# two-layer masked graph attention with layer normalisation and residual, over batches

A Trainium2 kernel in raw Bass, and a series of changes to it. Each change is traced through the code, then its result is given.

Batches are taken in pairs, and each pair passes through four phases: two layers for each of two parities. The sync engine loads inputs and stores outputs, and the scalar engine also issues a few DMAs. The tensor engine projects, scores and applies the attention in three passes over hi and lo parts of each operand, while the scalar and vector engines evacuate PSUM and, together with GPSIMD, split operands, mask, normalise and add the residual. Every engine but the sync engine runs its own `slot` program with two slots peeled at each end of a loop over pairs, and buffers per parity let neighbouring slots overlap. Semaphores with counts computed from pair and phase, such as `s.done(NS, i + 1)`, order producers against their readers.

## The inputs

The reference program's inputs, by name, type and shape:

~~~text
x: float32 [32, 256, 384]
adj: float32 [32, 256, 256]
L0_gnn_W_left: float32 [2, 384, 384]
L0_gnn_W_right: float32 [2, 384, 384]
L0_gnn_W_lin: float32 [2, 384, 384]
L0_gnn_b_lin: float32 [2, 384]
L0_gnn_ln_a: float32 [2, 384]
L0_gnn_ln_b: float32 [2, 384]
~~~

## The kernel

This version passes the check below.

~~~python
from contextlib import ExitStack
import concourse.bass as bass
from concourse import mybir
F32 = mybir.dt.float32
F32R = mybir.dt.float32r
ALU = mybir.AluOpType
ACT = mybir.ActivationFunctionType
P = 128
PAIR = 2
PHASES = 4
LN_EPS = 1e-3
SUM_EPS = 1e-10
OUT_EPS = 1e-5
PASSES = (("hi", "hi"), ("lo", "hi"), ("hi", "lo"))
class Slot:
    def __init__(self, pair, phase):
        self.pair, self.phase = pair, phase
        self.parity = phase % PAIR
        self.layer = phase // PAIR
        self.batch = pair * PAIR + self.parity
    @staticmethod
    def count(n):
        if isinstance(n, int):
            return max(n, 0)
        assert n.min_val > 0
        return n
    def shift(self, d):
        return Slot(self.pair + (self.phase + d) // PHASES, (self.phase + d) % PHASES)
    def done(self, per_slot, k):
        n = self.pair * (PHASES * per_slot) + (self.phase * per_slot + k)
        return self.count(n)
    def done_batch(self, per_batch, k):
        n = self.pair * (PAIR * per_batch) + (self.parity * per_batch + k)
        return self.count(n)
    def done_own(self, per, k):
        n = self.pair * per + k
        return self.count(n)
def build(nc, x, adj, w_left, w_right, w_lin, b_lin, ln_a, ln_b, out):
    B, S, H = x.shape
    L = w_left.shape[0]
    NS, NH = S // P, H // P
    assert S == 2 * P and H == 3 * P and L == 2 and B % PAIR == 0
    PAIRS = B // PAIR
    TEMPER = float(H) ** 0.5
    SCORES = 3 * P
    HL = H + 2
    TILE = 32
    QUARTERS = P // TILE
    DDOF = (H / (H - 1.0)) ** 0.5
    with ExitStack() as ctx:
        def sb(name, shape, dt=F32):
            return ctx.enter_context(nc.sbuf_tensor(name, shape, dt))
        def bank(name, shape):
            return ctx.enter_context(nc.psum_tensor(name, shape, F32))
        def sem(name):
            return ctx.enter_context(nc.semaphore(name))
        def parts(name, shape):
            return {"hi": sb(name + "_hi", shape, F32R), "lo": sb(name + "_lo", shape, F32R)}
        wr = parts("wr", [P, L, NH, H])
        wl = parts("wl", [P, L, NH, H])
        wt = parts("wt", [P, L, NH, H])
        w_stage = sb("w_stage", [P, 3, NH, H])
        b_row = sb("b_row", [P, L, H])
        a_row = sb("a_row", [P, H])
        c_row = sb("c_row", [P, H])
        a_col = sb("a_col", [P, NH])
        c_col = sb("c_col", [P, NH])
        ident = sb("ident", [P, P])
        later = sb("later", [P, NS, P])
        not_later = sb("not_later", [P, NS, P])
        half = sb("half", [P, NS])
        neg_half = sb("neg_half", [P, NS])
        x_tiles = sb("x_tiles", [P, PAIR, NH, S])
        x_t = sb("x_t", [P, PAIR, NH, S])
        x_res = sb("x_res", [P, PAIR, NS, H])
        adj_stage = sb("adj_stage", [P, PAIR, NS, S])
        adj_tiles = sb("adj_tiles", [P, PAIR, NS, S])
        mask = sb("mask", [P, PAIR, NS, SCORES])
        adj_t = sb("adj_t", [P, PAIR, NS, S])
        ht = parts("ht", [P, PAIR, NH, S])
        hl = parts("hl", [P, PAIR, NS, HL])
        y = sb("y", [P, PAIR, NS, H])
        h_full = sb("h_full", [P, NH, S])
        g = parts("g", [P, NH, 2 * S])
        hl_full = sb("hl_full", [P, NS, H])
        masked = sb("masked", [P, NS, SCORES])
        expd = sb("expd", [P, NS, S])
        p_full = sb("p_full", [P, NS, S])
        pt = parts("pt", [P, NS, S])
        z = sb("z", [P, NS, H])
        stats = sb("stats", [P, NS, 6])
        moments = sb("moments", [P, NS, 2])
        sum_eps = sb("sum_eps", [P, NS])
        std = sb("std", [P, NS])
        denom = sb("denom", [P, NS])
        inv_std = sb("inv_std", [P, NS])
        shift = sb("shift", [P, NS])
        out_stats = sb("out_stats", [P, NS, 6])
        out_moments = sb("out_moments", [P, NS, 2])
        out_var = sb("out_var", [P, PAIR, NS])
        out_inv = sb("out_inv", [P, PAIR, NS])
        out_mean = sb("out_mean", [P, PAIR, NS])
        out_shift = sb("out_shift", [P, PAIR, NS])
        proj = [bank(f"proj{c}", [P, 2 * S]) for c in range(NH)]
        score = [bank(f"score{j}", [P, 2 * S]) for j in range(NS)]
        ctx_ps = bank("ctx_ps", [P, NS, 2 * S])
        tr = bank("tr", [P, 2 * S])
        tr_bank = [tr[:, 0:S], ctx_ps[:, 0, 0:S], ctx_ps[:, 1, 0:S]]
        lin_bank = [[score[1][:, 0:H], ctx_ps[:, 0, 0:H], ctx_ps[:, 1, 0:H]], [proj[c][:, 0:H] for c in range(NH)]]
        w_loaded = [[sem(f"w{l}{n}_loaded") for n in ("right", "left", "lin")] for l in range(L)]
        rows_loaded = sem("rows_loaded")
        x_loaded = [sem(f"x_loaded{p}") for p in range(PAIR)]
        adj_loaded = [sem(f"adj_loaded{p}") for p in range(PAIR)]
        adj_tiles_loaded = [sem(f"adj_tiles_loaded{p}") for p in range(PAIR)]
        x_res_loaded = [sem(f"x_res_loaded{p}") for p in range(PAIR)]
        stored = [sem(f"stored{p}") for p in range(PAIR)]
        stored_half = sem("stored_half")
        last_y = sem("last_y")
        last_half_ready = sem("last_half_ready")
        consts_ready = sem("consts_ready")
        ident_filled = sem("ident_filled")
        ones_ready = sem("ones_ready")
        wt_done = sem("wt_done")
        wt_hi_ready = sem("wt_hi_ready")
        wt_lo_ready = sem("wt_lo_ready")
        w_hi_ready = sem("w_hi_ready")
        w_lo_ready = sem("w_lo_ready")
        ht_hi_ready = sem("ht_hi_ready")
        ht_lo_ready = sem("ht_lo_ready")
        g_done = sem("g_done")
        g_hi_ready = sem("g_hi_ready")
        g_lo_ready = sem("g_lo_ready")
        hl_done = sem("hl_done")
        hl_full_ready = sem("hl_full_ready")
        hl_hi_ready = sem("hl_hi_ready")
        hl_lo_ready = sem("hl_lo_ready")
        score_done = sem("score_done")
        masked_ready = sem("masked_ready")
        summed_ready = sem("summed_ready")
        exp_ready = sem("exp_ready")
        p_full_ready = sem("p_full_ready")
        p_hi_ready = sem("p_hi_ready")
        p_lo_ready = sem("p_lo_ready")
        ctx_done = sem("ctx_done")
        stats_ready = sem("stats_ready")
        sum_ready = sem("sum_ready")
        moments_ready = sem("moments_ready")
        std_ready = sem("std_ready")
        denom_ready = sem("denom_ready")
        inv_ready = sem("inv_ready")
        shift_ready = sem("shift_ready")
        normed_ready = sem("normed_ready")
        x_t_ready = sem("x_t_ready")
        adj_t_ready = sem("adj_t_ready")
        mask_ready = sem("mask_ready")
        transposed = sem("transposed")
        h_full_ready = sem("h_full_ready")
        weighted_ready = sem("weighted_ready")
        scaled_ready = sem("scaled_ready")
        rectified_ready = sem("rectified_ready")
        resid_ready = sem("resid_ready")
        out_stats_ready = sem("out_stats_ready")
        out_moments_ready = sem("out_moments_ready")
        out_var_ready = sem("out_var_ready")
        out_inv_ready = sem("out_inv_ready")
        out_shift_ready = sem("out_shift_ready")
        out_ready = sem("out_ready")
        def element(dram, b):
            size = dram.shape[1] * dram.shape[2]
            flat = dram.rearrange("b s h -> (b s h)")[bass.ds(b * size, size)]
            return flat.rearrange("(n p h) -> p n h", p=P, h=dram.shape[2])
        def tiles(dram, b, to, quarter):
            size = dram.shape[1] * dram.shape[2]
            flat = dram.rearrange("b s h -> (b s h)")[bass.ds(b * size, size)]
            rows = flat.rearrange("(t r k q c) -> q r k t c", r=TILE, q=QUARTERS, c=TILE, k=dram.shape[2] // P)
            return (to[quarter * TILE:(quarter + 1) * TILE].rearrange("r k (t c) -> r k t c", c=TILE),
                    rows[quarter])
        def ahead(eng, dram, b, *counts):
            for value in (b * (dram.shape[1] * dram.shape[2] * 4), *counts):
                if not isinstance(value, int):
                    eng.to_reg(value)
        block = ctx.enter_context(nc.Block())
        def run_slots(eng, slot, first, last):
            first()
            for phase in (0, 1):
                slot(Slot(0, phase), at_start=(phase == 0), at_end=False)
            with eng.Fori(0, PAIRS - 1) as pair:
                for phase in (2, 3):
                    slot(Slot(pair, phase), at_start=False, at_end=False)
                for phase in (0, 1):
                    slot(Slot(pair + 1, phase), at_start=False, at_end=False)
            for phase in (2, 3):
                slot(Slot(PAIRS - 1, phase), at_start=False, at_end=(phase == 3))
            last()
        LAST = Slot(PAIRS - 1, PHASES - 1)
        @block.sync
        def _(sp):
            def load_x(b, p, quarters=range(QUARTERS)):
                for quarter in quarters:
                    sp.dma_start(*tiles(x, b, x_tiles[:, p], quarter)).then_inc(x_loaded[p], 16)
            def load_adj(b, p):
                for quarter in range(QUARTERS):
                    sp.dma_start(*tiles(adj, b, adj_tiles[:, p], quarter)).then_inc(adj_tiles_loaded[p], 16)
                sp.dma_start(adj_stage[:, p], element(adj, b)).then_inc(adj_loaded[p], 16)
            def load_w(l, n, w):
                sp.dma_start(w_stage[:, n], w[l].rearrange("(k p) h -> p k h", p=P)).then_inc(w_loaded[l][n], 16)
            def first():
                load_x(0, 0, range(NS))
                load_w(0, 1, w_left)
                load_w(0, 2, w_lin)
                load_adj(0, 0)
                load_x(1, 1)
                load_adj(1, 1)
                for l in range(L):
                    sp.dma_start(b_row[:, l, :], b_lin[l].partition_broadcast(P)).then_inc(rows_loaded, 16)
                sp.dma_start(a_col[:, :], ln_a[0].rearrange("(k p) -> p k", p=P),
                             allow_slow_non_contiguous=True).then_inc(rows_loaded, 16)
                sp.dma_start(c_col[:, :], ln_b[0].rearrange("(k p) -> p k", p=P),
                             allow_slow_non_contiguous=True).then_inc(rows_loaded, 16)
                sp.dma_start(a_row[:, :], ln_a[1].partition_broadcast(P)).then_inc(rows_loaded, 16)
                sp.dma_start(c_row[:, :], ln_b[1].partition_broadcast(P)).then_inc(rows_loaded, 16)
                for n, w in enumerate((w_right, w_left)):
                    sp.wait_ge(w_lo_ready, (n + 1) * NH)
                    load_w(1, n, w)
                sp.wait_ge(wt_done, NH)
                load_w(1, 2, w_lin)
            def store(s):
                ahead(sp, out, s.batch, s.done_batch(NS, NS))
                sp.wait_ge(out_ready, s.done_batch(NS, NS))
                sp.dma_start(element(out, s.batch), y[:, s.parity]).then_inc(stored[s.parity], 16)
            def load_residual(s):
                ahead(sp, x, s.batch, s.done_own(16, 0))
                sp.wait_ge(stored[s.parity], s.done_own(16, 0))
                sp.dma_start(x_res[:, s.parity], element(x, s.batch)).then_inc(x_res_loaded[s.parity], 16)
            def load_next(s):
                ahead(sp, x, s.batch + PAIR, s.done_batch(1, 1))
                ahead(sp, adj, s.batch + PAIR)
                sp.wait_ge(x_t_ready, s.done_batch(1, 1))
                sp.wait_ge(mask_ready, s.done_batch(1, 1))
                load_x(s.batch + PAIR, s.parity)
                load_adj(s.batch + PAIR, s.parity)
            first()
            for phase in (0, 1):
                load_next(Slot(0, phase))
                load_residual(Slot(0, phase))
            with sp.Fori(0, PAIRS - 2) as pair:
                for phase in (0, 1):
                    load_next(Slot(pair + 1, phase))
                    store(Slot(pair, phase))
                    load_residual(Slot(pair + 1, phase))
            for phase in (0, 1):
                store(Slot(PAIRS - 2, phase))
                load_residual(Slot(PAIRS - 1, phase))
            store(LAST.shift(-1))
            sp.wait_ge(last_half_ready, 1)
            sp.dma_start(out[LAST.batch, P:S], y[:, LAST.parity, 1]).then_inc(stored_half, 16)
            sp.wait_ge(stored[0], 16 * PAIRS)
            sp.wait_ge(stored[1], 16 * (PAIRS - 1))
            sp.wait_ge(stored_half, 2 * 16)
        @block.tensor
        def _(pe):
            def transpose_lin(l, blocks):
                pe.wait_ge(w_loaded[l][2], 16)
                for k in blocks:
                    if l == 0:
                        pass
                    elif k < NS:
                        pe.wait_ge(hl_full_ready, k + 1)
                    else:
                        pe.wait_ge(g_lo_ready, k + 1)
                    for o in range(NH):
                        last = nc.tensor.transpose(lin_bank[l][k][:, o * P:(o + 1) * P],
                                                   w_stage[:, 2, o, k * P:(k + 1) * P], ident[:, :])
                    last.then_inc(wt_done, 1)
            def transpose_z(s):
                pe.wait_ge(normed_ready, s.shift(-2).done(NS, NS))
                pe.wait_ge(h_full_ready, s.done_batch(NH, 1 - NH))
                for k in range(NH):
                    for i in range(NS):
                        last = nc.tensor.transpose(tr_bank[k][:, i * P:(i + 1) * P],
                                                   z[:, i, k * P:(k + 1) * P], ident[:, :])
                    last.then_inc(transposed, 1)
            def project(s, c):
                if c < NS:
                    pe.wait_ge(hl_full_ready, s.done(NS, c + 1 - NS))
                if s.phase == 1 and isinstance(s.pair, int):
                    pe.wait_ge(wt_lo_ready, NH + c + 1)
                for w, at in ((wr, 0), (wl, S)):
                    for k in range(NH):
                        for n, (a, b) in enumerate(PASSES):
                            if c == 0 and at == 0 and n == 0:
                                pe.wait_ge(ht_hi_ready, s.done(NH, k + 1))
                            if c == 0 and n < 2:
                                part_ready = w_hi_ready if a == "hi" else w_lo_ready
                                pe.wait_ge(part_ready, (2 * s.layer + at // S) * NH + k + 1)
                            if c == 0 and at == 0 and n == 2:
                                pe.wait_ge(ht_lo_ready, s.done(NH, k + 1))
                            last = nc.tensor.matmul(proj[c][:, at:at + S],
                                                    w[a][:, s.layer, k, c * P:(c + 1) * P],
                                                    ht[b][:, s.parity, k, :],
                                                    start=(k == 0 and n == 0), stop=(k == NH - 1 and n == 2))
                last.then_inc(g_done, 1)
            def linear(s, i):
                pe.wait_ge(g_lo_ready, s.done(NH, i + 1))
                for k in range(NH):
                    if i == 0:
                        pe.wait_ge(wt_lo_ready, NH * s.layer + k + 1)
                    for n, (a, b) in enumerate(PASSES):
                        last = nc.tensor.matmul(proj[i][:, 0:H], ht[a][:, s.parity, k, i * P:(i + 1) * P],
                                                wt[b][:, s.layer, k, :],
                                                start=(k == 0 and n == 0), stop=(k == NH - 1 and n == 2))
                last.then_inc(hl_done, 1)
            def scores(s, j):
                if j == 0:
                    pe.wait_ge(g_lo_ready, s.done(NH, NH))
                pe.wait_ge(masked_ready, s.done(NS, j + 1 - NS))
                for k in range(NH):
                    for n, (a, b) in enumerate(PASSES):
                        last = nc.tensor.matmul(score[j][:, 0:SCORES], ht[a][:, s.parity, k, j * P:(j + 1) * P],
                                                g[b][:, k, j * P:j * P + SCORES],
                                                start=(k == 0 and n == 0), stop=(k == NH - 1 and n == 2))
                last.then_inc(score_done, 1)
            def context(s):
                pe.wait_ge(hl_lo_ready, s.done(NS, NS))
                pe.wait_ge(normed_ready, s.done(NS, 0))
                nxt = s.shift(1)
                if s is not LAST and nxt.layer == 1:
                    pe.wait_ge(h_full_ready, nxt.done_batch(NH, NH))
                for j in range(NS):
                    pe.wait_ge(p_lo_ready, s.done(NS, j + 1))
                    for i in range(NS):
                        q = i if j == 0 else 1 - i
                        for n, (a, b) in enumerate(PASSES):
                            wide = HL if b == "hi" else H
                            last = nc.tensor.matmul(ctx_ps[:, i, 0:wide], pt[a][:, j, q * P:(q + 1) * P],
                                                    hl[b][:, s.parity, j, 0:wide],
                                                    start=(j == 0 and n == 0), stop=(j == NS - 1 and n == 2))
                        if j == NS - 1:
                            last.then_inc(ctx_done, 1)
            def slot(s, at_start, at_end):
                prev, nxt = s.shift(-1), s.shift(1)
                project(s, 0)
                project(s, 1)
                if at_start:
                    transpose_lin(0, range(NH))
                if not at_start:
                    context(prev)
                project(s, 2)
                linear(s, 0)
                if not at_end and nxt.layer == 1:
                    transpose_z(nxt)
                linear(s, 1)
                if at_start:
                    transpose_lin(1, (0,))
                scores(s, 0)
                if at_start:
                    transpose_lin(1, (1, 2))
                scores(s, 1)
            def first():
                pe.wait_ge(consts_ready, 1)
                pe.wait_ge(ones_ready, PAIR * NS)
            def last():
                context(LAST)
            run_slots(pe, slot, first, last)
        @block.scalar
        def _(act):
            def take_w(l, n):
                w = (wr, wl)[n]
                act.wait_ge(w_loaded[l][n], 16)
                for k in range(NH):
                    nc.scalar.copy(w["hi"][:, l, k], w_stage[:, n, k]).then_inc(w_hi_ready, 1)
            def take_lin(l, blocks):
                for k in blocks:
                    act.wait_ge(wt_done, NH * l + k + 1)
                    nc.scalar.copy(wt["hi"][:, l, k, :], lin_bank[l][k]).then_inc(wt_hi_ready, 1)
            def take_h(s):
                act.wait_ge(score_done, s.done(NS, -NS))
                for k in range(NH):
                    if s.layer == 0:
                        act.wait_ge(x_t_ready, s.done_batch(1, 1))
                        nc.scalar.copy(ht["hi"][:, s.parity, k, :], x_t[:, s.parity, k, :]).then_inc(ht_hi_ready, 1)
                    else:
                        act.wait_ge(transposed, s.done_batch(NH, k + 1))
                        nc.scalar.activation(h_full[:, k, :], tr_bank[k], ACT.Relu, bias=c_col[:, k:k + 1],
                                             scale=a_col[:, k:k + 1]).then_inc(h_full_ready, 1)
            def take_g(s, c):
                act.wait_ge(g_done, s.done(NH, c + 1))
                act.wait_ge(score_done, s.done(NS, 0))
                nc.scalar.copy(g["hi"][:, c, :], proj[c][:, :]).then_inc(g_hi_ready, 1)
            def take_hl(s, i):
                act.wait_ge(hl_full_ready, s.done(NS, i + 1))
                act.wait_ge(ctx_done, s.done(NS, -NS))
                nc.scalar.copy(hl["hi"][:, s.parity, i, 0:H], hl_full[:, i, :]).then_inc(hl_hi_ready, 1)
            def exponent(s, j):
                act.wait_ge(summed_ready, s.done(NS, j + 1))
                act.wait_ge(p_full_ready, s.done(NS, j + 1 - NS))
                nc.scalar.activation(expd[:, j, :], masked[:, j, 0:S], ACT.Exp,
                                     scale=1.0 / TEMPER).then_inc(exp_ready, 1)
            def normalise(s):
                if s.layer == 0:
                    act.wait_ge(transposed, s.done_batch(NH, 0))
                else:
                    act.wait_ge(x_res_loaded[s.parity], s.done_own(16, 16))
                for i in range(NS):
                    act.wait_ge(shift_ready, s.done(NS, i + 1))
                    nc.scalar.activation(z[:, i, :] if s.layer == 0 else y[:, s.parity, i, :], ctx_ps[:, i, 0:H],
                                         ACT.Identity, bias=shift[:, i:i + 1],
                                         scale=inv_std[:, i:i + 1]).then_inc(normed_ready, 1)
            def rectify(s):
                for i in range(NS):
                    yi = y[:, s.parity, i, :]
                    act.wait_ge(scaled_ready, s.done_batch(NS, i + 1))
                    nc.scalar.activation(yi, yi, ACT.Relu).then_inc(rectified_ready, 1)
            def finish_block(s, i):
                nc.scalar.activation(y[:, s.parity, i, :], y[:, s.parity, i, :], ACT.Identity,
                                     bias=out_shift[:, s.parity, i:i + 1],
                                     scale=out_inv[:, s.parity, i:i + 1]).then_inc(out_ready, 1)
            def finish(s):
                act.wait_ge(out_shift_ready, s.done_batch(1, 1))
                for i in range(NS):
                    finish_block(s, i)
            def slot(s, at_start, at_end):
                prev, before, nxt = s.shift(-1), s.shift(-2), s.shift(1)
                if not at_start:
                    exponent(prev, 1)
                take_g(s, 0)
                if before.layer == 1 and not (isinstance(s.pair, int) and s.pair == 0):
                    rectify(before)
                if at_start:
                    take_lin(0, range(NH))
                take_g(s, 1)
                if not at_start:
                    normalise(prev)
                take_g(s, 2)
                if at_start:
                    take_w(1, 0)
                take_hl(s, 0)
                if not at_end:
                    take_h(nxt)
                if before.layer == 1 and not (isinstance(s.pair, int) and s.pair == 0):
                    finish(before)
                if at_start:
                    take_w(1, 1)
                take_hl(s, 1)
                if at_start:
                    take_lin(1, (0,))
                exponent(s, 0)
                if at_start:
                    take_lin(1, (1, 2))
                    act.wait_ge(rows_loaded, 6 * 16)
            def first():
                act.dma_start(w_stage[:, 0], w_right[0].rearrange("(k p) h -> p k h", p=P)).then_inc(w_loaded[0][0], 16)
                for quarter in range(NS, QUARTERS):
                    act.dma_start(*tiles(x, 0, x_tiles[:, 0], quarter)).then_inc(x_loaded[0], 16)
                take_h(Slot(0, 0))
                for n in range(2):
                    take_w(0, n)
            def last():
                exponent(LAST, 1)
                rectify(LAST.shift(-1))
                finish(LAST.shift(-1))
                act.wait_ge(out_shift_ready, LAST.done_batch(1, 1))
                finish_block(LAST, 0)
                act.wait_ge(out_ready, LAST.done_batch(NS, 1))
                act.dma_start(out[LAST.batch, 0:P], y[:, LAST.parity, 0]).then_inc(stored_half, 16)
            run_slots(act, slot, first, last)
        @block.vector
        def _(dve):
            def split_lin(l, blocks):
                for k in blocks:
                    dve.wait_ge(wt_hi_ready, NH * l + k + 1)
                    nc.vector.tensor_tensor(wt["lo"][:, l, k, :], lin_bank[l][k], wt["hi"][:, l, k, :].bitcast(F32),
                                            ALU.subtract).then_inc(wt_lo_ready, 1)
            def transpose_x(s):
                dve.wait_ge(x_loaded[s.parity], s.done_own(16 * QUARTERS, 16 * QUARTERS))
                nc.vector.transpose(x_t[:, s.parity].rearrange("p k s -> p (k s)"),
                                    x_tiles[:, s.parity].rearrange("p k s -> p (k s)")).then_inc(x_t_ready, 1)
            def transpose_adj(s):
                dve.wait_ge(adj_tiles_loaded[s.parity], s.done_own(16 * QUARTERS, 16 * QUARTERS))
                for j in range(NS):
                    for n in range(NS):
                        i = n if j == 0 else 1 - n
                        nc.vector.transpose(adj_t[:, s.parity, j, n * P:(n + 1) * P],
                                            adj_tiles[:, s.parity, j, i * P:(i + 1) * P]).then_inc(adj_t_ready, 1)
            def split_h(s):
                for k in range(NH):
                    hi, lo = (ht[a][:, s.parity, k, :] for a in ("hi", "lo"))
                    if s.layer == 1:
                        dve.wait_ge(h_full_ready, s.done_batch(NH, k + 1))
                        nc.vector.tensor_copy(hi, h_full[:, k, :]).then_inc(ht_hi_ready, 1)
                    dve.wait_ge(ht_hi_ready, s.done(NH, k + 1))
                    nc.vector.tensor_tensor(lo, h_full[:, k, :] if s.layer else x_t[:, s.parity, k, :], hi.bitcast(F32),
                                            ALU.subtract).then_inc(ht_lo_ready, 1)
            def split_g(s, c):
                dve.wait_ge(g_hi_ready, s.done(NH, c + 1))
                nc.vector.tensor_tensor(g["lo"][:, c, :], proj[c][:, :], g["hi"][:, c, :].bitcast(F32),
                                        ALU.subtract).then_inc(g_lo_ready, 1)
            def add_bias(s, i):
                dve.wait_ge(hl_done, s.done(NS, i + 1))
                dve.wait_ge(hl_lo_ready, s.done(NS, i + 1 - NS))
                nc.vector.tensor_tensor(hl_full[:, i, :], proj[i][:, 0:H], b_row[:, s.layer, :],
                                        ALU.add).then_inc(hl_full_ready, 1)
            def mask_scores(s, j):
                dve.wait_ge(score_done, s.done(NS, j + 1))
                dve.wait_ge(mask_ready, s.done_batch(1, 1))
                dve.wait_ge(exp_ready, s.done(NS, j + 1 - NS))
                nc.vector.tensor_tensor(masked[:, j, :], score[j][:, 0:SCORES], mask[:, s.parity, j, :],
                                        ALU.mult).then_inc(masked_ready, 1)
                dve.wait_ge(masked_ready, s.done(NS, j + 1))
                nc.vector.tensor_tensor(masked[:, j, 0:P], masked[:, j, 0:P], masked[:, j, 2 * P:3 * P],
                                        ALU.add).then_inc(summed_ready, 1)
            def weigh(s, j):
                dve.wait_ge(exp_ready, s.done(NS, j + 1))
                nc.vector.tensor_tensor(p_full[:, j, :], expd[:, j, :], adj_t[:, s.parity, j, :],
                                        ALU.mult).then_inc(p_full_ready, 1)
            def take_p(s, j):
                dve.wait_ge(p_full_ready, s.done(NS, j + 1))
                dve.wait_ge(ctx_done, s.done(NS, 0))
                nc.vector.tensor_copy(pt["hi"][:, j, :], p_full[:, j, :]).then_inc(p_hi_ready, 1)
            def split_p(s, j):
                dve.wait_ge(p_hi_ready, s.done(NS, j + 1))
                nc.vector.tensor_tensor(pt["lo"][:, j, :], p_full[:, j, :], pt["hi"][:, j, :].bitcast(F32),
                                        ALU.subtract).then_inc(p_lo_ready, 1)
            def norm_scalars(s):
                for i in range(NS):
                    dve.wait_ge(ctx_done, s.done(NS, i + 1))
                    nc.vector.bn_stats(stats[:, i, :], ctx_ps[:, i, 0:H]).then_inc(stats_ready, 1)
                    dve.wait_ge(stats_ready, s.done(NS, i + 1))
                    nc.vector.tensor_scalar(sum_eps[:, i:i + 1], ctx_ps[:, i, H:H + 1], LN_EPS, LN_EPS * SUM_EPS,
                                            ALU.mult, ALU.add).then_inc(sum_ready, 1)
                    nc.vector.bn_aggr(moments[:, i, :], stats[:, i, :]).then_inc(moments_ready, 1)
                if s is LAST:
                    centre(s)
                for i in range(NS):
                    dve.wait_ge(sum_ready, s.done(NS, i + 1))
                    dve.wait_ge(std_ready, s.done(NS, i + 1))
                    nc.vector.scalar_tensor_tensor(denom[:, i:i + 1], std[:, i:i + 1], DDOF, sum_eps[:, i:i + 1],
                                                   ALU.mult, ALU.add).then_inc(denom_ready, 1)
                    dve.wait_ge(denom_ready, s.done(NS, i + 1))
                    nc.vector.reciprocal(inv_std[:, i:i + 1], denom[:, i:i + 1]).then_inc(inv_ready, 1)
                    if s is not LAST:
                        dve.wait_ge(inv_ready, s.done(NS, i + 1))
                        nc.vector.scalar_tensor_tensor(shift[:, i:i + 1], moments[:, i, 0:1], -1.0,
                                                       inv_std[:, i:i + 1], ALU.mult,
                                                       ALU.mult).then_inc(shift_ready, 1)
            def centre(s):
                dve.wait_ge(moments_ready, s.done(NS, NS))
                dve.wait_ge(x_res_loaded[s.parity], s.done_own(16, 16))
                for i in range(NS):
                    nc.vector.scalar_tensor_tensor(y[:, s.parity, i, :], ctx_ps[:, i, 0:H], moments[:, i, 0:1],
                                                   a_row[:, :], ALU.subtract, ALU.mult).then_inc(last_y, 1)
            def scale(s):
                for i in range(NS):
                    yi = y[:, s.parity, i, :]
                    dve.wait_ge(inv_ready, s.done(NS, i + 1))
                    dve.wait_ge(last_y, i + 1)
                    nc.vector.scalar_tensor_tensor(yi, yi, inv_std[:, i:i + 1], c_row[:, :], ALU.mult,
                                                   ALU.add).then_inc(last_y, 1)
            def add_residual(s):
                for i in range(NS):
                    yi = y[:, s.parity, i, :]
                    dve.wait_ge(last_y, NS + i + 1)
                    nc.vector.scalar_tensor_tensor(yi, yi, 0.0, x_res[:, s.parity, i, :], ALU.max,
                                                   ALU.add).then_inc(resid_ready, 1)
            def measure(s, i):
                dve.wait_ge(resid_ready, s.done_batch(NS, i + 1))
                nc.vector.bn_stats(out_stats[:, i, :], y[:, s.parity, i, :]).then_inc(out_stats_ready, 1)
            def out_variance(s):
                for i in range(NS):
                    nc.vector.bn_aggr(out_moments[:, i, :], out_stats[:, i, :]).then_inc(out_moments_ready, 1)
                dve.wait_ge(out_moments_ready, s.done_batch(NS, NS))
                nc.vector.tensor_scalar(out_var[:, s.parity, :], out_moments[:, :, 1], OUT_EPS, None,
                                        ALU.add).then_inc(out_var_ready, 1)
                nc.vector.tensor_copy(out_mean[:, s.parity, :], out_moments[:, :, 0]).then_inc(out_var_ready, 1)
            def out_scalars(s):
                dve.wait_ge(out_inv_ready, s.done_batch(1, 1))
                nc.vector.scalar_tensor_tensor(out_shift[:, s.parity, :], out_mean[:, s.parity, :], -1.0,
                                               out_inv[:, s.parity, :], ALU.mult,
                                               ALU.mult).then_inc(out_shift_ready, 1)
            def slot(s, at_start, at_end):
                prev, before, nxt = s.shift(-1), s.shift(-2), s.shift(1)
                output_before = before.layer == 1 and not (isinstance(s.pair, int) and s.pair == 0)
                if not at_start:
                    mask_scores(prev, 1)
                    weigh(prev, 0)
                    take_p(prev, 0)
                    weigh(prev, 1)
                    split_p(prev, 0)
                    take_p(prev, 1)
                    split_p(prev, 1)
                split_g(s, 0)
                if at_start:
                    split_lin(0, range(NH))
                if s.layer == 0:
                    transpose_adj(s)
                if output_before:
                    for i in range(NS):
                        measure(before, i)
                    dve.wait_ge(out_stats_ready, before.done_batch(NS, NS))
                split_g(s, 1)
                if output_before:
                    out_variance(before)
                if not at_start:
                    norm_scalars(prev)
                if at_start:
                    transpose_x(nxt)
                split_g(s, 2)
                if output_before:
                    out_scalars(before)
                more = s.phase == PAIR and not (isinstance(s.pair, int) and s.pair == PAIRS - 1)
                if more:
                    transpose_x(s.shift(2))
                if at_start:
                    dve.wait_ge(rows_loaded, 6 * 16)
                add_bias(s, 0)
                if more:
                    transpose_x(s.shift(3))
                if not at_end:
                    split_h(nxt)
                add_bias(s, 1)
                if at_start:
                    split_lin(1, (0,))
                mask_scores(s, 0)
                if at_start:
                    split_lin(1, (1, 2))
            def first():
                ones = [hl["hi"][:, p, i, H:HL].bitcast(F32) for p in range(PAIR) for i in range(NS)]
                for t in ones:
                    nc.vector.memset(t, 1.0).then_inc(ones_ready, 1)
                transpose_x(Slot(0, 0))
                split_h(Slot(0, 0))
                for n, w in enumerate((wr, wl)):
                    for k in range(NH):
                        dve.wait_ge(w_hi_ready, n * NH + k + 1)
                        nc.vector.tensor_tensor(w["lo"][:, 0, k], w_stage[:, n, k], w["hi"][:, 0, k].bitcast(F32),
                                                ALU.subtract).then_inc(w_lo_ready, 1)
            def last():
                before = LAST.shift(-1)
                mask_scores(LAST, 1)
                weigh(LAST, 0)
                take_p(LAST, 0)
                weigh(LAST, 1)
                split_p(LAST, 0)
                take_p(LAST, 1)
                split_p(LAST, 1)
                for i in range(NS):
                    measure(before, i)
                dve.wait_ge(out_stats_ready, before.done_batch(NS, NS))
                out_variance(before)
                norm_scalars(LAST)
                out_scalars(before)
                scale(LAST)
                add_residual(LAST)
                for i in range(NS):
                    measure(LAST, i)
                dve.wait_ge(out_stats_ready, LAST.done_batch(NS, NS))
                out_variance(LAST)
                out_scalars(LAST)
                dve.wait_ge(out_shift_ready, LAST.done_batch(1, 1))
                yi = y[:, LAST.parity, 1, :]
                nc.vector.tensor_scalar(yi, yi, out_inv[:, LAST.parity, 1:2], out_shift[:, LAST.parity, 1:2],
                                        ALU.mult, ALU.add).then_inc(last_half_ready, 1)
            run_slots(dve, slot, first, last)
        @block.gpsimd
        def _(pool):
            def deviation(s):
                for i in range(NS):
                    pool.wait_ge(moments_ready, s.done(NS, i + 1))
                    pool.wait_ge(denom_ready, s.done(NS, i + 1 - NS))
                    nc.gpsimd.tensor_tensor(std[:, i:i + 1], moments[:, i, 1:2], half[:, i:i + 1],
                                            ALU.pow).then_inc(std_ready, 1)
            def out_deviation(s):
                pool.wait_ge(out_var_ready, s.done_batch(2, 2))
                nc.gpsimd.tensor_tensor(out_inv[:, s.parity, :], out_var[:, s.parity, :], neg_half[:, :],
                                        ALU.pow).then_inc(out_inv_ready, 1)
            def add_residual(s, i):
                yi = y[:, s.parity, i, :]
                pool.wait_ge(rectified_ready, s.done_batch(NS, i + 1))
                nc.gpsimd.tensor_tensor(yi, yi, x_res[:, s.parity, i, :], ALU.add).then_inc(resid_ready, 1)
            def split_hl(s, i):
                pool.wait_ge(hl_hi_ready, s.done(NS, i + 1))
                nc.gpsimd.tensor_tensor(hl["lo"][:, s.parity, i, 0:H], hl_full[:, i, :],
                                        hl["hi"][:, s.parity, i, 0:H].bitcast(F32),
                                        ALU.subtract).then_inc(hl_lo_ready, 1)
            def make_mask(s):
                m, a, at = mask[:, s.parity], adj_stage[:, s.parity], adj_t[:, s.parity]
                pool.wait_ge(adj_t_ready, s.done_batch(4, 4))
                pool.wait_ge(adj_loaded[s.parity], s.done_own(16, 16))
                pool.wait_ge(masked_ready, s.done(NS, -NS))
                diagonal = a.rearrange("p n (m q) -> p (n m) q", q=P)[:, 0::NS + 1, :]
                nc.gpsimd.tensor_tensor(m[:, :, 0:P], diagonal, later[:, :, :], ALU.mult)
                nc.gpsimd.tensor_tensor(m[:, :, 2 * P:3 * P], at[:, :, 0:P], not_later[:, :, :], ALU.mult)
                nc.gpsimd.tensor_copy(m[:, 0, P:2 * P], a[:, 0, P:2 * P])
                nc.gpsimd.tensor_copy(m[:, 1, P:2 * P], at[:, 1, P:2 * P]).then_inc(mask_ready, 1)
            def scale(s, i):
                yi = y[:, s.parity, i, :]
                pool.wait_ge(normed_ready, s.done(NS, i + 1))
                nc.gpsimd.tensor_tensor(yi, yi, a_row[:, :], ALU.mult).then_inc(weighted_ready, 1)
                pool.wait_ge(weighted_ready, s.done_batch(NS, i + 1))
                nc.gpsimd.tensor_tensor(yi, yi, c_row[:, :], ALU.add).then_inc(scaled_ready, 1)
            def slot(s, at_start, at_end):
                prev, before = s.shift(-1), s.shift(-2)
                output = not at_start and prev.layer == 1
                output_before = before.layer == 1 and not (isinstance(s.pair, int) and s.pair == 0)
                if output_before:
                    for i in range(NS):
                        add_residual(before, i)
                    out_deviation(before)
                if not at_start:
                    deviation(prev)
                if s.layer == 0:
                    make_mask(s)
                for i in range(NS):
                    split_hl(s, i)
                    if output:
                        scale(prev, i)
                if at_start:
                    for n, w in enumerate((wr, wl)):
                        for k in range(NH):
                            pool.wait_ge(w_hi_ready, (2 + n) * NH + k + 1)
                            nc.gpsimd.tensor_tensor(w["lo"][:, 1, k], w_stage[:, n, k],
                                                    w["hi"][:, 1, k].bitcast(F32),
                                                    ALU.subtract).then_inc(w_lo_ready, 1)
            def first():
                nc.gpsimd.memset(ident[:, :], 1.0).then_inc(ident_filled, 1)
                pool.wait_ge(ident_filled, 1)
                nc.gpsimd.affine_select(out=ident[:, :], in_=ident[:, :], pattern=[[-1, P]], compare_op=ALU.is_equal,
                                        fill=0.0, base=0, channel_multiplier=1).then_inc(consts_ready, 1)
                nc.gpsimd.memset(half[:, :], 0.5)
                nc.gpsimd.memset(neg_half[:, :], -0.5)
                nc.gpsimd.memset(later[:, :, :], 1.0).then_inc(ident_filled, 1)
                nc.gpsimd.memset(not_later[:, :, :], 1.0).then_inc(ident_filled, 1)
                pool.wait_ge(ident_filled, 3)
                for j in range(NS):
                    nc.gpsimd.affine_select(out=later[:, j, :], in_=later[:, j, :], pattern=[[1, P]],
                                            compare_op=ALU.is_gt, fill=0.0, base=0,
                                            channel_multiplier=-1).then_inc(consts_ready, 1)
                    nc.gpsimd.affine_select(out=not_later[:, j, :], in_=not_later[:, j, :], pattern=[[-1, P]],
                                            compare_op=ALU.is_ge, fill=0.0, base=0,
                                            channel_multiplier=1).then_inc(consts_ready, 1)
                pool.wait_ge(consts_ready, 1 + 2 * NS)
            def last():
                for i in range(NS):
                    add_residual(LAST.shift(-1), i)
                out_deviation(LAST.shift(-1))
                deviation(LAST)
                out_deviation(LAST)
            run_slots(pool, slot, first, last)
_INS = ["x", "adj", "L0_gnn_W_left", "L0_gnn_W_right", "L0_gnn_W_lin", "L0_gnn_b_lin", "L0_gnn_ln_a", "L0_gnn_ln_b"]
def kernel(**inputs):
    import numpy as _np
    import concourse.bacc as _bacc
    from concourse import mybir as _mybir
    from concourse.bass_utils import run_bass_kernel_spmd as _run
    nc = _bacc.Bacc("TRN2", target_bir_lowering=False, num_devices=1)
    arrays, args = {}, []
    for name in _INS:
        a = _np.ascontiguousarray(inputs[name])
        arrays[f"in_{name}"] = a
        args.append(nc.dram_tensor(f"in_{name}", a.shape, _mybir.dt.from_np(a.dtype), kind="ExternalInput").ap())
    out = nc.dram_tensor("out_0", inputs["x"].shape, _mybir.dt.float32, kind="ExternalOutput").ap()
    build(nc, *args, out)
    r = _run(nc, [arrays], core_ids=[0])
    return r.results[0]["out_0"]
~~~

## The check

Each version is built for the chip and then run in the instruction-level simulator with its race detector on. The run must end, and the outputs must be finite and agree with the reference within bounds. A version can fail by a data race (a PSUM bank conflict among them), a semaphore race, a deadlock, NaN or inf, wrong values, a read of memory that it has not written, or a refusal by the build. The simulator fills memory that was never written with NaN and refuses most reads of bytes that still belong to an earlier tile.

## Change 1, to the kernel above

~~~diff
--- before.py
+++ after.py
@@ -636,6 +636,7 @@
                                                 ALU.subtract).then_inc(w_lo_ready, 1)
             def last():
                 before = LAST.shift(-1)
+                dve.wait_ge(rows_loaded, 4 * 16)
                 mask_scores(LAST, 1)
                 weigh(LAST, 0)
                 take_p(LAST, 0)
@@ -694,6 +695,7 @@
                 nc.gpsimd.tensor_copy(m[:, 1, P:2 * P], at[:, 1, P:2 * P]).then_inc(mask_ready, 1)
             def scale(s, i):
                 yi = y[:, s.parity, i, :]
+                pool.wait_ge(rows_loaded, 4 * 16)
                 pool.wait_ge(normed_ready, s.done(NS, i + 1))
                 nc.gpsimd.tensor_tensor(yi, yi, a_row[:, :], ALU.mult).then_inc(weighted_ready, 1)
                 pool.wait_ge(weighted_ready, s.done_batch(NS, i + 1))
~~~

The change adds a wait for `4 * 16` on `rows_loaded` at the start of the vector engine's `last()` and at the start of GPSIMD's `scale`. Two things are to be checked: whether `a_row` and `c_row` have fully landed before `scale` reads them, and whether a wait for `4 * 16` is well defined on `rows_loaded`, which six DMAs increment.

The sync engine puts six DMAs on `rows_loaded`: two for `b_row`, then `a_col`, `c_col`, `a_row` and `c_row`, 6 × 16 = 96 in all. The scalar engine closes its first slot with `act.wait_ge(rows_loaded, 6 * 16)`, a value that exists only once all six have landed. `scale` is first called in phase 3 of pair 0, for phase 2, and waits for `normed_ready` of 2 × 2 + 1 = 5. That count comes from `normalise`, which the scalar engine runs only behind its wait for 96. Both rows have landed before `scale` reads them.

The Trainium skill ("DMA: Bandwidth & Descriptors") states that an intermediate count does not tell which bytes have landed, so 64 alone vouches for no row. Ahead of `scale(prev, 0)`, though, `split_hl(s, 0)` waits for `hl_hi_ready` of 7, raised by the scalar engine in phase 3, so `rows_loaded` already stands at 96. The vector engine passed `dve.wait_ge(rows_loaded, 6 * 16)` in its first slot. Both new waits are met on arrival.

Verdict: it passes the check.

Result: the version passed the check.

## Change 2, to the kernel above

~~~diff
--- before.py
+++ after.py
@@ -195,8 +195,8 @@
         LAST = Slot(PAIRS - 1, PHASES - 1)
         @block.sync
         def _(sp):
-            def load_x(b, p, quarters=range(QUARTERS)):
-                for quarter in quarters:
+            def load_x(b, p):
+                for quarter in range(QUARTERS):
                     sp.dma_start(*tiles(x, b, x_tiles[:, p], quarter)).then_inc(x_loaded[p], 16)
             def load_adj(b, p):
                 for quarter in range(QUARTERS):
@@ -205,7 +205,7 @@
             def load_w(l, n, w):
                 sp.dma_start(w_stage[:, n], w[l].rearrange("(k p) h -> p k h", p=P)).then_inc(w_loaded[l][n], 16)
             def first():
-                load_x(0, 0, range(NS))
+                load_x(0, 0)
                 load_w(0, 1, w_left)
                 load_w(0, 2, w_lin)
                 load_adj(0, 0)
~~~

The change drops the `quarters` argument of `load_x`, so that the sync engine's `first()` issues all four quarters of batch 0, and leaves the scalar engine's `first()` as it is. Two things are to be checked: whether `x_loaded[0]` rises by exactly `16 * QUARTERS` per load that `transpose_x` counts, and whether every write into `x_tiles[:, 0]` is ordered against other accesses of the same bytes.

`load_x(0, 0)` now issues four DMAs from the sync engine, and the scalar engine's `first()` still issues quarters 2 and 3 through `range(NS, QUARTERS)`. Six DMAs raise `x_loaded[0]` to 6 × 16 = 96, while `transpose_x` waits for `16 * QUARTERS` = 64 in pair 0. A count of 64 can therefore be made up with part of a quarter still outstanding.

For quarter 2, `to[quarter * TILE:(quarter + 1) * TILE]` is partitions 64 to 95 of `x_tiles[:, 0]`, and both engines write them. The scalar engine issues its copy behind the `w_right` load, the sync engine as its third DMA, and neither waits for anything first. The Trainium skill ("DMA: Bandwidth & Descriptors") names the completion semaphore as the ordering an author has between DMAs. None is waited on here, so the two writes into `x_tiles` are unordered, a data race. It is met ahead of the wrong count, because both DMAs stand near the front of their queues and the count matters only from `transpose_x`'s wait on.

Verdict: it fails with a data race.

Result: the version failed with a data race.

~~~text
RaceCondition: Single-core race (core 0)
WRITE(x_tiles) without proper synchronization with prior op WRITE(x_tiles) that updates x_loaded0 to 48, but this WRITE only waited on x_loaded0 >= 0. Both are SDMA packets (numbered per (queue, engine) ring, over the whole run, in the order their producers registered them): prior is packets on HWDGE queue of Activation (qActDynamicHW) engines 0,1,2,3,4,5,6,7,8,9,10,11,12,13,14,15 (#1 on engine 0); current is packets on HWDGE queue of SP (qSPDynamicHW) engines 0,1,2,3,4,5,6,7,8,9,10,11,12,13,14,15 (#2 on engine 0): different DMA queues, and nothing but a waited semaphore orders packets across  [cut]
[cut]
~~~

## Change 3, to the kernel above

~~~diff
--- before.py
+++ after.py
@@ -210,20 +210,20 @@
                 load_w(0, 2, w_lin)
                 load_adj(0, 0)
                 load_x(1, 1)
-                load_adj(1, 1)
+                for n, w in enumerate((w_right, w_left)):
+                    sp.wait_ge(w_lo_ready, (n + 1) * NH)
+                    load_w(1, n, w)
                 for l in range(L):
                     sp.dma_start(b_row[:, l, :], b_lin[l].partition_broadcast(P)).then_inc(rows_loaded, 16)
+                sp.wait_ge(wt_done, NH)
+                load_w(1, 2, w_lin)
+                load_adj(1, 1)
                 sp.dma_start(a_col[:, :], ln_a[0].rearrange("(k p) -> p k", p=P),
                              allow_slow_non_contiguous=True).then_inc(rows_loaded, 16)
                 sp.dma_start(c_col[:, :], ln_b[0].rearrange("(k p) -> p k", p=P),
                              allow_slow_non_contiguous=True).then_inc(rows_loaded, 16)
                 sp.dma_start(a_row[:, :], ln_a[1].partition_broadcast(P)).then_inc(rows_loaded, 16)
                 sp.dma_start(c_row[:, :], ln_b[1].partition_broadcast(P)).then_inc(rows_loaded, 16)
-                for n, w in enumerate((w_right, w_left)):
-                    sp.wait_ge(w_lo_ready, (n + 1) * NH)
-                    load_w(1, n, w)
-                sp.wait_ge(wt_done, NH)
-                load_w(1, 2, w_lin)
             def store(s):
                 ahead(sp, out, s.batch, s.done_batch(NS, NS))
                 sp.wait_ge(out_ready, s.done_batch(NS, NS))
@@ -421,37 +421,42 @@
                     finish_block(s, i)
             def slot(s, at_start, at_end):
                 prev, before, nxt = s.shift(-1), s.shift(-2), s.shift(1)
+                output_before = before.layer == 1 and not (isinstance(s.pair, int) and s.pair == 0)
                 if not at_start:
                     exponent(prev, 1)
                 take_g(s, 0)
-                if before.layer == 1 and not (isinstance(s.pair, int) and s.pair == 0):
+                if output_before:
                     rectify(before)
                 if at_start:
                     take_lin(0, range(NH))
                 take_g(s, 1)
-                if not at_start:
+                if output_before and s.phase == 1:
+                    finish(before.shift(-1))
+                if not at_start and prev.layer == 0:
                     normalise(prev)
                 take_g(s, 2)
+                if not at_start and prev.layer == 1:
+                    normalise(prev)
                 if at_start:
                     take_w(1, 0)
                 take_hl(s, 0)
                 if not at_end:
                     take_h(nxt)
-                if before.layer == 1 and not (isinstance(s.pair, int) and s.pair == 0):
-                    finish(before)
                 if at_start:
                     take_w(1, 1)
                 take_hl(s, 1)
                 if at_start:
                     take_lin(1, (0,))
                 exponent(s, 0)
+                if output_before and s.phase == 1:
+                    finish(before)
                 if at_start:
                     take_lin(1, (1, 2))
                     act.wait_ge(rows_loaded, 6 * 16)
             def first():
-                act.dma_start(w_stage[:, 0], w_right[0].rearrange("(k p) h -> p k h", p=P)).then_inc(w_loaded[0][0], 16)
                 for quarter in range(NS, QUARTERS):
                     act.dma_start(*tiles(x, 0, x_tiles[:, 0], quarter)).then_inc(x_loaded[0], 16)
+                act.dma_start(w_stage[:, 0], w_right[0].rearrange("(k p) h -> p k h", p=P)).then_inc(w_loaded[0][0], 16)
                 take_h(Slot(0, 0))
                 for n in range(2):
                     take_w(0, n)
@@ -593,20 +598,14 @@
                     split_lin(0, range(NH))
                 if s.layer == 0:
                     transpose_adj(s)
-                if output_before:
-                    for i in range(NS):
-                        measure(before, i)
-                    dve.wait_ge(out_stats_ready, before.done_batch(NS, NS))
                 split_g(s, 1)
-                if output_before:
-                    out_variance(before)
+                if output_before and s.phase == 1:
+                    out_scalars(before.shift(-1))
                 if not at_start:
                     norm_scalars(prev)
                 if at_start:
                     transpose_x(nxt)
                 split_g(s, 2)
-                if output_before:
-                    out_scalars(before)
                 more = s.phase == PAIR and not (isinstance(s.pair, int) and s.pair == PAIRS - 1)
                 if more:
                     transpose_x(s.shift(2))
@@ -621,6 +620,10 @@
                 if at_start:
                     split_lin(1, (0,))
                 mask_scores(s, 0)
+                if output_before and s.phase == 0:
+                    out_variance(before)
+                if output_before and s.phase == 1:
+                    out_scalars(before)
                 if at_start:
                     split_lin(1, (1, 2))
             def first():
@@ -705,15 +708,18 @@
                 if output_before:
                     for i in range(NS):
                         add_residual(before, i)
-                    out_deviation(before)
                 if not at_start:
                     deviation(prev)
                 if s.layer == 0:
                     make_mask(s)
                 for i in range(NS):
+                    if i == 1 and output_before and s.phase == 1:
+                        out_deviation(before)
                     split_hl(s, i)
                     if output:
                         scale(prev, i)
+                if output_before and s.phase == 0:
+                    out_deviation(before)
                 if at_start:
                     for n, w in enumerate((wr, wl)):
                         for k in range(NH):
~~~

The change reorders the initial loads, moves `normalise`, `finish`, `out_scalars` and `out_deviation`, and removes the `measure` calls from the vector engine's `slot`. Two things are to be checked: whether `out_stats` is written for each layer-1 slot before `out_variance` reads it, and whether `out_var_ready` reaches the count for which `out_deviation` waits in both phases.

`out_stats` is written by `measure`, through `nc.vector.bn_stats(out_stats[:, i, :], y[:, s.parity, i, :])`. After the diff `measure` is called only in the vector engine's `last()`, behind the whole loop. `out_variance(before)` stays in `slot` for phase 0, behind `mask_scores(s, 0)`. Its first call is in phase 0 of pair 1, for phase 2 of pair 0, and `nc.vector.bn_aggr(out_moments[:, i, :], out_stats[:, i, :])` there takes six values per partition that have never been written. The wait on `out_stats_ready` left `slot` together with `measure`. The engine reads uninitialised `out_stats`.

Each `out_variance` adds 2 to `out_var_ready`. `out_deviation` waits for 2 on behalf of phase 2 of pair 0 and for 4 on behalf of phase 3. In phase 1 of pair 1 the vector engine calls `out_scalars` twice and `out_variance` not at all, and the second call waits for `out_inv_ready` of 2; GPSIMD raises that only after `out_var_ready` of 4, and the next `out_variance` stands behind the vector engine's wait. That circle closes one slot after the bad read, so the read is met first.

Verdict: it reads memory that it has not written, or goes out of bounds.

Result: the version read memory that it had not written, or went out of bounds.

~~~text
RuntimeError: Attempt to read data for sbuf tensor out_stats (id: 52) accessed memory that's uninitialized
~~~

## Change 4, to the kernel above

~~~diff
--- before.py
+++ after.py
@@ -381,6 +381,10 @@
                         nc.scalar.copy(ht["hi"][:, s.parity, k, :], x_t[:, s.parity, k, :]).then_inc(ht_hi_ready, 1)
                     else:
                         act.wait_ge(transposed, s.done_batch(NH, k + 1))
+                        nc.scalar.activation(ht["hi"][:, s.parity, k, :], tr_bank[k], ACT.Relu,
+                                             bias=c_col[:, k:k + 1],
+                                             scale=a_col[:, k:k + 1]).then_inc(ht_hi_ready, 1)
+                        act.wait_ge(ht_lo_ready, s.done(NH, k + 1 - NH))
                         nc.scalar.activation(h_full[:, k, :], tr_bank[k], ACT.Relu, bias=c_col[:, k:k + 1],
                                              scale=a_col[:, k:k + 1]).then_inc(h_full_ready, 1)
             def take_g(s, c):
@@ -421,10 +425,11 @@
                     finish_block(s, i)
             def slot(s, at_start, at_end):
                 prev, before, nxt = s.shift(-1), s.shift(-2), s.shift(1)
+                output_before = before.layer == 1 and not (isinstance(s.pair, int) and s.pair == 0)
                 if not at_start:
                     exponent(prev, 1)
                 take_g(s, 0)
-                if before.layer == 1 and not (isinstance(s.pair, int) and s.pair == 0):
+                if output_before:
                     rectify(before)
                 if at_start:
                     take_lin(0, range(NH))
~~~

The change makes the scalar engine's `take_h` write layer-1 `ht["hi"]` from `tr_bank` and wait on `ht_lo_ready` before it writes `h_full`; `split_h` is unchanged. Two things are to be checked: whether `ht_hi_ready` rises by exactly `NH` per slot, as its waiters count, and whether all writes to a block of `ht["hi"]` are ordered against each other and against `project`'s reads.

Phases 0 and 1 raise `ht_hi_ready` by `NH` = 3 each, to 6. For phase 2 of pair 0, `take_h` now adds three, and `split_h` still adds three through `nc.vector.tensor_copy(hi, h_full[:, k, :]).then_inc(ht_hi_ready, 1)`. The count ends at 12 where its waiters reckon with 9, so phase 3's waits for 10, 11 and 12 are met before its blocks are written.

Block 0 of phase 2 already shows the damage. The vector engine's copy waits for `h_full_ready` of 1, which the scalar engine raises behind its own write to `ht["hi"]`, so the two writes are ordered. `project` waits for `ht_hi_ready` of 7, and the scalar engine's write alone supplies it. Of the other waits ahead of its first two matmuls, `hl_full_ready` of 3 comes from `add_bias(s, 0)`, which the vector engine runs ahead of `split_h(nxt)`, and those on `w_hi_ready` and `w_lo_ready` of 7 concern the layer-1 weights; `ht_lo_ready` is awaited before the third matmul. The first two matmuls may therefore read `ht["hi"]` while `split_h` overwrites the same bytes, and the copy waits for none of those matmuls. This is a data race on `ht["hi"]`, met one phase before the miscounted waits of phase 3.

Verdict: it fails with a data race.

Result: the version failed with a data race.

~~~text
RaceCondition: Single-core race (core 0)
WRITE(ht_hi) without proper synchronization with prior op READ(ht_hi) which is PE instruction #218, but this WRITE is only synchronized with PE instructions through #185.
Prior Instruction I-587 :  PE Matmult wait:S[w_lo_ready]>=7 out=[dt.float32@proj0_set:[[512, 128], [1, 256]]] in=[dt.float32r@ht_hi_set:[[1536, 128], [1, 256]], dt.float32r@wr_lo_set+1152:[[2304, 128], [1, 128]]] start_tensor_calc=False stop_tensor_calc=False tile_size=(128, 128) tile_position=(0, 0) 
Current Instruction I-2072 : DVE TensorCopy wait:S[h_full_ready]>=1 out=[dt.float32r@ht_hi_set:[[1536, 128], [1, 256]]] in=[dt.float32@h_full_set:[[768, 128], [1, 256]]]  update:S[ht_hi_ready]++1
~~~
